# Chunk-1 seat table for padding rows: its placement in the tensor and vector programs at trip k == 2, and its PSUM bank

A Trainium2 kernel in raw Bass, reviewed for correctness before it was run.

## The reference

~~~python
import numpy as np
import jax
import jax.numpy as jnp
def _softmax(x, axis=-1):
    return jax.nn.softmax(x, axis=axis)
def _gelu(x):
    return jax.nn.gelu(x, approximate=True)
def _silu(x):
    return jax.nn.silu(x)
def _sigmoid(x):
    return jax.nn.sigmoid(x)
def _layernorm(x, axis=-1, eps=1e-05):
    m = jnp.mean(x, axis=axis, keepdims=True)
    v = jnp.var(x, axis=axis, keepdims=True)
    return (x - m) / jnp.sqrt(v + eps)
def _scatter_add(tgt, idx, src, axis=0):
    return tgt.at[idx].add(src)
def _segment_sum(src, seg, n):
    return jax.ops.segment_sum(src, seg, n)
kernel_name = 'mk_vit_tower_cls_d1_tok_img2048_r4_cd61d4'
def setup_inputs(seed: int=0):
    np.random.seed(seed)
    _w = jnp.asarray
    def _rec_inputs():
        import jax
        import jax.numpy as jnp
        _rk = jax.random.key(seed)
        x = -0.00340659 + 1.00146 * jax.random.normal(jax.random.fold_in(_rk, 1), (16, 256, 64, 2), jnp.float32)
        cls_tok = 0.02 * jax.random.normal(jax.random.fold_in(_rk, 5), (1, 1, 512), jnp.float32)
        return (x, cls_tok)
    x, cls_tok = _rec_inputs()
    def _L0_tok_setup():
        import jax, jax.numpy as jnp
        import numpy as np
        CH, H, N, N_SSM, SEQ_L = (1, 256, 64, 256, 512)
        def _kernel(C_ri, log_dt, B_ri, inv_A_real, A_imag, L):
            C = C_ri[..., 0] + 1j * C_ri[..., 1]
            B = B_ri[..., 0] + 1j * B_ri[..., 1]
            A = -jnp.exp(inv_A_real) + 1j * A_imag
            rep = log_dt.shape[0] // inv_A_real.shape[0]
            B = jnp.tile(B, (rep, 1))
            A = jnp.tile(A, (rep, 1))
            dt = jnp.exp(log_dt)
            dtA = A * dt[:, None]
            Ct = B[None] * C / (1.0 - dtA / 2) * dt[:, None]
            dA = (1.0 + dtA / 2) / (1.0 - dtA / 2)
            dA_log = jnp.log(dA)
            l = jnp.arange(L, dtype=jnp.float32)
            V = jnp.exp(dA_log[:, :, None] * l)
            K = 2.0 * jnp.einsum('chn,hnl->chl', Ct, V).real
            return K
        key = jax.random.key(seed)
        ks = jax.random.split(key, 5)
        return {'C_ri': jax.random.normal(ks[0], (CH, H, N, 2), dtype=jnp.float32), 'log_dt': jax.random.normal(ks[1], (H,), dtype=jnp.float32), 'B_ri': jax.random.normal(ks[2], (N_SSM, N, 2), dtype=jnp.float32), 'inv_A_real': jax.random.normal(ks[3], (N_SSM, N), dtype=jnp.float32), 'A_imag': jax.random.normal(ks[4], (N_SSM, N), dtype=jnp.float32), 'L': SEQ_L}
    _L0_tok_all = _L0_tok_setup()
    _L0_tok_in = {k: v for k, v in _L0_tok_all.items() if k in ('log_dt', 'B_ri', 'inv_A_real', 'A_imag')}
    del _L0_tok_all
    def _L0_attn_setup():
        import jax, jax.numpy as jnp
        import numpy as np
        B, T, D, S = (8, 1024, 512, 128)
        def _layernorm(x, gamma, beta, eps=1e-05):
            mu = jnp.mean(x, axis=-1, keepdims=True)
            var = jnp.var(x, axis=-1, keepdims=True)
            return (x - mu) * jax.lax.rsqrt(var + eps) * gamma + beta
        key = jax.random.key(seed)
        ks = jax.random.split(key, 9)
        sd = 0.02
        return {'x': jax.random.normal(ks[0], (B, T, D), dtype=jnp.float32), 'gamma': jnp.ones((D,), dtype=jnp.float32), 'beta': jnp.zeros((D,), dtype=jnp.float32), 'W_in': jax.random.normal(ks[1], (D, 3 * S), dtype=jnp.float32) * sd, 'b_in': jnp.zeros((3 * S,), dtype=jnp.float32), 'W_out': jax.random.normal(ks[2], (S, D), dtype=jnp.float32) * sd, 'b_out': jnp.zeros((D,), dtype=jnp.float32), 'W_skip': jax.random.normal(ks[3], (D, D), dtype=jnp.float32) * sd, 'b_skip': jnp.zeros((D,), dtype=jnp.float32)}
    _L0_attn_all = _L0_attn_setup()
    _L0_attn_in = {k: v for k, v in _L0_attn_all.items() if k in ('gamma', 'beta', 'W_in', 'b_in', 'W_out', 'b_out', 'W_skip', 'b_skip')}
    del _L0_attn_all
    def _L0_ffn_setup():
        import jax, jax.numpy as jnp
        import numpy as np
        B, S, D = (4, 128, 512)
        E, K, H = (8, 2, 352)
        HS = 2 * 352
        ALPHA = 0.001
        W_SCALE = 0.02
        def _moe_forward(hidden_states, gate_w, w_gate, w_up, w_down, sw_gate, sw_up, sw_down):
            b, s, d = hidden_states.shape
            x = hidden_states.reshape(-1, d)
            T = x.shape[0]
            logits = x @ gate_w
            scores = jax.nn.softmax(logits, axis=-1)
            topk_w, topk_idx = jax.lax.top_k(scores, K)
            mask = jax.nn.one_hot(topk_idx, E, dtype=scores.dtype).sum(axis=1)
            ce = mask.mean(axis=0)
            Pi = scores.mean(axis=0)
            aux_loss = (Pi * ce * E).sum() * ALPHA
            comb = jnp.zeros((T, E), dtype=x.dtype)
            comb = comb.at[jnp.arange(T)[:, None], topk_idx].add(topk_w)
            g = jax.nn.silu(jnp.einsum('td,edh->teh', x, w_gate)) * jnp.einsum('td,edh->teh', x, w_up)
            routed = jnp.einsum('teh,ehd,te->td', g, w_down, comb)
            shared = jax.nn.silu(x @ sw_gate) * (x @ sw_up) @ sw_down
            out = (routed + shared).reshape(b, s, d)
            return (out, aux_loss)
        key = jax.random.key(seed)
        ks = jax.random.split(key, 8)
        rn = lambda k, sh: jax.random.normal(k, sh, dtype=jnp.float32)
        return {'hidden_states': rn(ks[0], (B, S, D)), 'gate_w': rn(ks[1], (D, E)) * W_SCALE, 'w_gate': rn(ks[2], (E, D, H)) * W_SCALE, 'w_up': rn(ks[3], (E, D, H)) * W_SCALE, 'w_down': rn(ks[4], (E, H, D)) * W_SCALE, 'sw_gate': rn(ks[5], (D, HS)) * W_SCALE, 'sw_up': rn(ks[6], (D, HS)) * W_SCALE, 'sw_down': rn(ks[7], (HS, D)) * W_SCALE}
    _L0_ffn_all = _L0_ffn_setup()
    _L0_ffn_in = {k: v for k, v in _L0_ffn_all.items() if k in ('gate_w', 'w_gate', 'w_up', 'w_down', 'sw_gate', 'sw_up', 'sw_down')}
    del _L0_ffn_all
    return {'x': x, 'cls_tok': cls_tok, 'L0_tok_log_dt': _L0_tok_in['log_dt'], 'L0_tok_B_ri': _L0_tok_in['B_ri'], 'L0_tok_inv_A_real': _L0_tok_in['inv_A_real'], 'L0_tok_A_imag': _L0_tok_in['A_imag'], 'L0_attn_gamma': _L0_attn_in['gamma'], 'L0_attn_beta': _L0_attn_in['beta'], 'L0_attn_W_in': _L0_attn_in['W_in'], 'L0_attn_b_in': _L0_attn_in['b_in'], 'L0_attn_W_out': _L0_attn_in['W_out'], 'L0_attn_b_out': _L0_attn_in['b_out'], 'L0_attn_W_skip': _L0_attn_in['W_skip'], 'L0_attn_b_skip': _L0_attn_in['b_skip'], 'L0_ffn_gate_w': _L0_ffn_in['gate_w'], 'L0_ffn_w_gate': _L0_ffn_in['w_gate'], 'L0_ffn_w_up': _L0_ffn_in['w_up'], 'L0_ffn_w_down': _L0_ffn_in['w_down'], 'L0_ffn_sw_gate': _L0_ffn_in['sw_gate'], 'L0_ffn_sw_up': _L0_ffn_in['sw_up'], 'L0_ffn_sw_down': _L0_ffn_in['sw_down']}
def reference(x, cls_tok, L0_tok_log_dt, L0_tok_B_ri, L0_tok_inv_A_real, L0_tok_A_imag, L0_attn_gamma, L0_attn_beta, L0_attn_W_in, L0_attn_b_in, L0_attn_W_out, L0_attn_b_out, L0_attn_W_skip, L0_attn_b_skip, L0_ffn_gate_w, L0_ffn_w_gate, L0_ffn_w_up, L0_ffn_w_down, L0_ffn_sw_gate, L0_ffn_sw_up, L0_ffn_sw_down):
    import jax
    import jax.numpy as jnp
    def _L0_tok_ref(C_ri, log_dt, B_ri, inv_A_real, A_imag, L):
        import jax, jax.numpy as jnp
        import numpy as np
        CH, H, N, N_SSM, SEQ_L = (1, 256, 64, 256, 512)
        def _kernel(C_ri, log_dt, B_ri, inv_A_real, A_imag, L):
            C = C_ri[..., 0] + 1j * C_ri[..., 1]
            B = B_ri[..., 0] + 1j * B_ri[..., 1]
            A = -jnp.exp(inv_A_real) + 1j * A_imag
            rep = log_dt.shape[0] // inv_A_real.shape[0]
            B = jnp.tile(B, (rep, 1))
            A = jnp.tile(A, (rep, 1))
            dt = jnp.exp(log_dt)
            dtA = A * dt[:, None]
            Ct = B[None] * C / (1.0 - dtA / 2) * dt[:, None]
            dA = (1.0 + dtA / 2) / (1.0 - dtA / 2)
            dA_log = jnp.log(dA)
            l = jnp.arange(L, dtype=jnp.float32)
            V = jnp.exp(dA_log[:, :, None] * l)
            K = 2.0 * jnp.einsum('chn,hnl->chl', Ct, V).real
            return K
        return _kernel(C_ri, log_dt, B_ri, inv_A_real, A_imag, L)
    def _L0_attn_ref(x, gamma, beta, W_in, b_in, W_out, b_out, W_skip, b_skip):
        import jax, jax.numpy as jnp
        import numpy as np
        B, T, D, S = (8, 1024, 512, 128)
        def _layernorm(x, gamma, beta, eps=1e-05):
            mu = jnp.mean(x, axis=-1, keepdims=True)
            var = jnp.var(x, axis=-1, keepdims=True)
            return (x - mu) * jax.lax.rsqrt(var + eps) * gamma + beta
        u = _layernorm(x, gamma, beta)
        gates = jnp.einsum('btd,de->bte', u, W_in) + b_in
        S_ = W_out.shape[0]
        delta, b_proj, c_proj = (gates[..., :S_], gates[..., S_:2 * S_], gates[..., 2 * S_:])
        alpha = jax.nn.sigmoid(delta)
        tc = jnp.tanh(c_proj)
        def step(h, inp):
            a_t, b_t, tc_t = inp
            h = (1.0 - a_t) * h + a_t * b_t
            return (h, h * tc_t)
        h0 = jnp.zeros((x.shape[0], S_), dtype=x.dtype)
        _, y = jax.lax.scan(step, h0, (alpha.transpose(1, 0, 2), b_proj.transpose(1, 0, 2), tc.transpose(1, 0, 2)))
        y = y.transpose(1, 0, 2)
        out = jnp.einsum('bts,sd->btd', y, W_out) + b_out
        out = out + jnp.einsum('btd,de->bte', x, W_skip) + b_skip
        return out
    def _L0_ffn_ref(hidden_states, gate_w, w_gate, w_up, w_down, sw_gate, sw_up, sw_down):
        import jax, jax.numpy as jnp
        import numpy as np
        B, S, D = (4, 128, 512)
        E, K, H = (8, 2, 352)
        HS = 2 * 352
        ALPHA = 0.001
        W_SCALE = 0.02
        def _moe_forward(hidden_states, gate_w, w_gate, w_up, w_down, sw_gate, sw_up, sw_down):
            b, s, d = hidden_states.shape
            x = hidden_states.reshape(-1, d)
            T = x.shape[0]
            logits = x @ gate_w
            scores = jax.nn.softmax(logits, axis=-1)
            topk_w, topk_idx = jax.lax.top_k(scores, K)
            mask = jax.nn.one_hot(topk_idx, E, dtype=scores.dtype).sum(axis=1)
            ce = mask.mean(axis=0)
            Pi = scores.mean(axis=0)
            aux_loss = (Pi * ce * E).sum() * ALPHA
            comb = jnp.zeros((T, E), dtype=x.dtype)
            comb = comb.at[jnp.arange(T)[:, None], topk_idx].add(topk_w)
            g = jax.nn.silu(jnp.einsum('td,edh->teh', x, w_gate)) * jnp.einsum('td,edh->teh', x, w_up)
            routed = jnp.einsum('teh,ehd,te->td', g, w_down, comb)
            shared = jax.nn.silu(x @ sw_gate) * (x @ sw_up) @ sw_down
            out = (routed + shared).reshape(b, s, d)
            return (out, aux_loss)
        out, _aux = _moe_forward(hidden_states, gate_w, w_gate, w_up, w_down, sw_gate, sw_up, sw_down)
        return out
    h = _L0_tok_ref(x, L0_tok_log_dt, L0_tok_B_ri, L0_tok_inv_A_real, L0_tok_A_imag, 512)
    h = jnp.concatenate([jnp.broadcast_to(cls_tok, (h.shape[0], 1, h.shape[2])), h], axis=1)
    h = h + _L0_attn_ref(_layernorm(h, axis=-1), L0_attn_gamma, L0_attn_beta, L0_attn_W_in, L0_attn_b_in, L0_attn_W_out, L0_attn_b_out, L0_attn_W_skip, L0_attn_b_skip)
    h = h + _L0_ffn_ref(_layernorm(h, axis=-1), L0_ffn_gate_w, L0_ffn_w_gate, L0_ffn_w_up, L0_ffn_w_down, L0_ffn_sw_gate, L0_ffn_sw_up, L0_ffn_sw_down)
    return h
_drawn_inputs = setup_inputs
def setup_inputs(seed=0):
    import zlib
    import numpy as np
    out = dict(_drawn_inputs(seed))
    spreads = {'L0_attn_gamma': (1.0, 0.6),
     'L0_attn_beta': (0.0, 0.8),
     'L0_attn_b_in': (0.0, 0.8),
     'L0_attn_b_out': (0.0, 0.1),
     'L0_attn_b_skip': (0.0, 0.1)}
    factors = {'L0_ffn_gate_w': 6.678,
     'L0_ffn_w_gate': 6.11,
     'L0_ffn_w_up': 5.955,
     'L0_ffn_w_down': 5.973,
     'L0_ffn_sw_gate': 8.0,
     'L0_ffn_sw_up': 8.0,
     'L0_ffn_sw_down': 8.0}
    for name, (base, spread) in spreads.items():
        noise = np.random.default_rng([zlib.crc32(name.encode()), seed]).standard_normal(out[name].shape)
        drawn = base * np.exp(spread * noise) if base else spread * noise
        out[name] = jnp.asarray(drawn.astype(out[name].dtype))
    for name, factor in factors.items():
        out[name] = (out[name] * factor).astype(out[name].dtype)
    return out
~~~

## The kernel before

This version deadlocked:

~~~text
DeadlockException: Deadlock detected!
simulate(): machine quiescent with 40 timeline(s) still parked — deadlock:
  core 0 I-10312: parked on SemWait { wait: SyncWait { sync_type: semaphore, id: 144, ant_name: Some("c_out"), wait_mode: sem_ge_imm, wait_value: Some(6), wait_reg: None }, receive_overhead_ns: 4 }
  core 0 I-11305: parked on SemWait { wait: SyncWait { sync_type: semaphore, id: 144, ant_name: Some("c_out"), wait_mode: sem_ge_imm, wait_value: Some(6), wait_reg: None }, receive_overhead_ns: 11 }
  core 0 I-1993: parked on SemWait { wait: SyncWait { sync_type: semaphore, id: 146, ant_name: Some("c_st3"), wait_mode: sem_ge_imm, wait_value: Some(6), wait_reg: None }, receive_overhead_ns: 8 }
  core 0 I-3688: parked on DeviceAcquire { device: Engine { engine: PE, component: WAIT_STAGE }, role: OTHER, parts: DeviceParts { mask: 65535, mode: 0 } }
  core 0 I-3688: parked on SemWait { wait: SyncWait { sync_type: semaphore, id: 179, ant_name: Some("c_qm"), wait_mode: sem_ge_imm, wait_value: Some(1), wait_reg: None }, receive_overhead_ns: 29 }
  core 0 I-3689: parked on DeviceAcquire { device: Engine { engine: PE, component: WAIT_STAGE }, role: OTHER, parts: DeviceParts { mask: 65535, mode: 0 } }
  core 0 I-3690: parked on DeviceAcquire { device: Engine { engine: PE, component: WAIT_STAGE }, role: OTHER, parts: DeviceParts { mask: 65535, mode: 0 } }
[cut]
~~~

Parts that the change does not touch are left out, as marked.

~~~python
import concourse.bass as bass
from concourse import mybir
from contextlib import ExitStack
F32 = mybir.dt.float32
F16 = mybir.dt.float16
I32 = mybir.dt.int32
ALU = mybir.AluOpType
ACT = mybir.ActivationFunctionType
AX = mybir.AxisListType
P = 128
B, T, N, D = 16, 256, 64, 512
S = 128
E, H = 8, 352
HS = 2 * H
EPS = 1e-5
KD = D // P
J = T // 2
NB = 8
NA = D // NB
TC = 16
JC = TC // 2
NCH = T // TC
TOK = B * TC
TILES = 1 + 2 * NCH
SHM = 5
SHT = HS - SHM * P
KH = (H + P - 1) // P
HK = [min(P, H - i * P) for i in range(KH)]
SW, SX, SY = 64.0, 256.0, 4.0
SXW = 1.0 / (SX * SW)
CAP = ((B * T + 1 + P - 1) // P + 1) * P
NSLOT = (2 * (B * T + 1) + E * (P - 1)) // P
ZERO = E * CAP
ZT = NSLOT - 2 * (B * T + 1) // P
DUMP = ZERO + ZT * P
NR = DUMP + 2 * P
UG = (KD // 2) * 2 * 2 * H
UD = KH * 2 * (D // 2)
UW = UG + UD
XW = 2 * D + 32
UNROLL = 8
PER_POOL, PER_DVE = 1, 49
# ... lines 43 to 48 left out
class Region:
    def __init__(self, ap):
        self.ap, self.at = ap, 0
    def take(self, shape, dt):
        n = (1 if dt == F16 else 2)
        for d in shape[1:]:
            n *= d
        v = self.ap[:, self.at:self.at + n]
        self.at += n
        if dt != F16:
# ... lines 59 to 87 left out
def vit_tower(nc, x, cls_tok, log_dt, b_ri, inv_a_real, a_imag, gamma, beta, w_in, b_in, w_out, b_out,
              w_skip, b_skip, gate_w, w_gate, w_up, w_down, sw_gate, sw_up, sw_down, out):
    top = ExitStack()
    def sem(name):
        return top.enter_context(nc.semaphore(name))
    def sb_in(stack):
        return lambda name, shape, dt: stack.enter_context(nc.sbuf_tensor(name, shape, dt))
    hs_d = nc.dram_tensor("h_tok", [NCH, NB, 2, P, NA], F32).ap()
    xs_d = nc.dram_tensor("x_slots", [NR, XW], F16).ap()
    out_rows = out.rearrange("b t d -> (b t) d")
    pads_d = nc.dram_tensor("pads", [E, 4, P, 16], I32).ap()
    w16_d = nc.dram_tensor("w_halves", [2 * E, P, UW], F16).ap()
    with top:
        keep = sb_in(top)
        psum = [top.enter_context(nc.psum_tensor(f"bank{i}", [P, D], F32)) for i in range(8)]
# ... lines 103 to 116 left out
        roti = keep("roti", [P, E], I32)
        qrow = keep("qrow", [P, P], F16)
        pads = keep("pads_s", [P, E, 16], I32)
        cab = keep("cab", [P, 2, 2], F16)
        wexp = keep("wexp", [P, 2 * E, UW], F16)
        low = Region(wexp[:, 0:E, :].rearrange("p u w -> p (u w)"))
# ... lines 123 to 128 left out
        wout = high.take([P, 2, D], F16)
        late = Region(high.ap[:, high.at:])
        x2T = high.take([P, 2, KD, TOK], F16)
        x3T = high.take([P, 2, KD, TOK], F16)
# ... lines 133 to 146 left out
        ph = low.take([P, 2, NB, J], F32)
        early = Region(low.ap[:, low.at:])
        et = low.take([P, 4, JC, NA], F32)
        pp = low.take([P, 2, JC, NB, B], F32)
        pt = low.take([P, 2, JC, NB, B], F32)
        ea = low.take([P, 2, JC, NA], F32)
        with ExitStack() as ph0:
# ... lines 154 to 173 left out
            NST = len(st)
# ... lines 175 to 243 left out
            def _(sp):
# ... lines 245 to 247 left out
                sp.dma_start(bj[:], b_ri.rearrange("(j t) n r -> j (t n) r", t=2)).then_inc(p_in, 16)
                sp.dma_start(gam[:], gamma.rearrange("(k p) -> p k", p=P), allow_slow_non_contiguous=True).then_inc(p_in, 16)
                sp.dma_start(bet[:], beta.rearrange("(k p) -> p k", p=P), allow_slow_non_contiguous=True).then_inc(p_in, 16)
                sp.dma_start(bin_[:], b_in.rearrange("(k p) -> p k", p=P), allow_slow_non_contiguous=True).then_inc(p_in, 16)
                sp.dma_start(bo[:, 0, :], b_out.rearrange("(a n) -> a n", a=1)).then_inc(p_in, 16)
                sp.dma_start(bo[:, 1, :], b_skip.rearrange("(a n) -> a n", a=1)).then_inc(p_in, 16)
# ... lines 254 to 256 left out
                none = xs_d[ZERO:ZERO + ZT * P, :].bitcast(I32).rearrange("(z p) w -> p z w", p=P)
                sp.dma_start(none[:, :, 0:D], zrow[:].bitcast(I32)[:, 0:D].rearrange("p (o w) -> p o w", o=1).broadcast_to([P, ZT, D])).then_inc(p_z, 16)
                sp.dma_start(none[:, :, D:D + 16], zt[:]).then_inc(p_z, 16)
                for i, (kind, src, n) in enumerate(jobs):
# ... lines 261 to 351 left out
            def _(v):
                ch = Chain(v, p_v)
                link = ch.link
                TT, TS, STT = nc.vector.tensor_tensor, nc.vector.tensor_scalar, nc.vector.scalar_tensor_tensor
# ... lines 356 to 370 left out
                w = lambda i: pw_[:, i, :]
                dtb = pw_[:, 0, 0:2].rearrange("p (t o) -> p t o", o=1).broadcast_to([P, 2, N])
                two = lambda ap: ap.rearrange("p (t n) -> p t n", t=2)
                link(TT(two(w(2)), two(w(1)), dtb, ALU.mult))
                link(TS(w(2), w(2), -0.5, None, ALU.mult))
# ... lines 376 to 403 left out
                def cmul(dst, a, b, n):
                    m = lambda i: mtmp[:, i].rearrange("p r (n j) -> p r n j", j=J)[:, :, 0:n, :]
                    for r in range(2):
                        w = b[:, r:r + 1].rearrange("p r (o j) -> p r o j", o=1).broadcast_to([P, 2, n, J])
                        (ch.do if r == 0 else link)(TT(m(r), a, w, ALU.mult))
                    ch.do(TT(dst[:, 0], m(0)[:, 0], m(1)[:, 1], ALU.subtract))
# ... lines 410 to 451 left out
                ch.do(nc.vector.memset(pads[:], 0))
                ch.do(nc.vector.tensor_copy(qrow[:], qi[:]))
                ch.do(nc.vector.tensor_copy(tokf[:, 12:12 + TILES - 1], toki[:, 1:TILES]))
                link(TS(tokf[:, 0:7], jn[:, 1:8], float(TC), None, ALU.mult))
                link(TT(tokf[:, 0:7], pcol[:].broadcast_to([P, 7]), tokf[:, 0:7], ALU.is_ge))
                link(nc.vector.tensor_reduce(c16, tokf[:, 0:7], AX.X, ALU.add))
                link(STT(crow, c16, -float(TC), pcol[:], ALU.mult, ALU.add))
                link(TS(crow, crow, 1.0, None, ALU.add))
                for i in range(2):
                    ch.do(TS(cab[:, i, 0:1], c16, 8.0 * i, None, ALU.add))
                    link(nc.vector.tensor_copy(cab[:, i, 1:2], crow))
                link(STT(crow, c16, float(T + 1 - TC), pcol[:], ALU.mult, ALU.add))
                link(TS(tok[:, 1:TILES], tokf[:, 12:12 + TILES - 1], crow, None, ALU.add))
# ... lines 465 to 472 left out
        mixed = Region(sb("mixed", [P, 8 * D], F16)[:])
        gated = Region(mixed.ap)
        hx = mixed.take([P, 2, D], F32)
        hc = mixed.take([P, 2, D], F32)
# ... lines 477 to 480 left out
        x2w = Region(sb("x2w", [P, 4 * D], F16)[:])
        results = Region(x2w.ap)
        x2r = x2w.take([P, 2, 2, D], F16)
        yo = [results.take([P, D], F32) for b in range(2)]
# ... lines 485 to 499 left out
        gates = Region(sb("gates", [P, 10 * TOK], F16)[:])
        compares = Region(gates.ap)
        turned = Region(gates.ap)
        gT2 += [turned.take([P, 2, KH, P], F16) for b in range(3)]
        th = gates.take([P, TOK], F32)
# ... lines 505 to 516 left out
        tokens = Region(sb("tokens", [P, 4 * JC * NA], F16)[:])
        chosen = Region(tokens.ap)
        hst = tokens.take([P, JC, 2, NA], F32)
        own = chosen.take([P, NSLOT, E], F32)
        jt = chosen.take([P, 6, NSLOT], F32)
        matches = Region(sb("matches", [P, E * P], F16)[:])
        counts = Region(matches.ap)
        ohq = matches.take([P, E, P], F16)
        cmp1 = counts.take([P, E, TILES], F32)
        pq = sb("pq", [P, 4, 2, E], F32)
        rb = sb("rb", [P, 2, E], F32)
        base = sb("base", [P, E], F32)
# ... lines 529 to 540 left out
        rows_in = Region(sb("rows_in", [P, 4 * HK2 * H + 2 * KH * (D // 2) + HK2 * 4 * H + KH * D], F16)[:])
        slots_in = Region(rows_in.ap)
        rgu = rows_in.take([P, 2, HK2, H], F32)
        rdn = rows_in.take([P, KH, D // 2], F32)
# ... lines 545 to 548 left out
        BX = [psum[0], psum[3]]
        BU = [psum[1], psum[2]]
        BD, BS, BY, BG, BB = psum[3], psum[4], psum[5], psum[6], psum[7]
# ... lines 552 to 604 left out
        LAST = NCH + 1
# ... lines 606 to 621 left out
        GB, UB, DB = psum[1], psum[2], psum[5]
# ... lines 623 to 626 left out
        c_ri = sem("c_ri")
        c_qm = sem("c_qm")
        c_qp = sem("c_qp")
        c_pd = sem("c_pd")
        c_pw = sem("c_pw")
# ... lines 632 to 663 left out
        AHEAD = UNROLL - 4
        turns = lambda i, b: (i - b % 4) * 4 + 16
        xcount = lambda i, b: (i - b) * (32 // UNROLL) + 32
        with nc.Block() as block:
            @block.sync
            def _(sp):
                w_g = w_gate.rearrange("e (s k p) n -> (e s) p k n", s=2, p=P)
                w_u = w_up.rearrange("e (s k p) n -> (e s) p k n", s=2, p=P)
                one = lambda ap, u: ap[bass.ds(u, 1)]
                def load_unit(u):
                    for g, w in enumerate((w_g, w_u)):
# ... lines 675 to 687 left out
                def body(k):
# ... lines 689 to 696 left out
                    elif k + 1 == 0:
                        sp.dma_start(hx[:, 0, :], cls_tok.rearrange("a b d -> (a b) d").broadcast_to([P, D])).then_inc(c_hx, 32)
                    if htok(k - 1):
                        sp.wait_ge(c_wl, k - 1)
# ... lines 701 to 703 left out
                    if isinstance(k, int) and k == NCH:
                        sp.wait_ge(c_ri, 1)
                        sp.wait_ge(c_pw, 64)
                        for e in range(E):
# ... lines 708 to 711 left out
                            sp.dma_start(xs_d[bass.ds(row, 3 * P), 0:2 * D].bitcast(I32).rearrange("(i p) w -> p i w", p=P),
                                         zrow[:, 0:2 * D].bitcast(I32).rearrange("p (o w) -> p o w", o=1).broadcast_to([P, 3, D])).then_inc(c_z, 16)
                    if isinstance(k, int) and k == LAST:
                        sp.wait_ge(c_wo, 32 * NCH)
# ... lines 716 to 757 left out
                for b in range(2):
                    sp.wait_ge(d_ys[b], 16 * ((NSLOT + 1 - b) // 2))
                sp.dma_start(out[1:B, 0, :], out[0:1, 0, :].broadcast_to([B - 1, D])).then_inc(d_cl, 16)
                sp.wait_ge(d_cl, 16)
            @block.gpsimd
            def _(gp):
# ... lines 764 to 768 left out
                TT, TS = nc.gpsimd.tensor_tensor, nc.gpsimd.tensor_scalar
# ... lines 770 to 772 left out
                def body(k):
# ... lines 774 to 778 left out
                    if has(k - 1):
# ... lines 780 to 788 left out
                        for i in range(tiles(n)):
                            for c in range(2):
                                nc.gpsimd.indirect_dma_start(
                                    out=xs_d.bitcast(I32), out_offset=bass.IndirectOffsetOnAxis(ap=sl[:, i, c:c + 1], axis=0),
                                    in_=x3w[:, i, :].bitcast(I32), in_offset=None,
                                ).then_inc(c_sca, 32 // tiles(n))
# ... lines 795 to 809 left out
                def add_rows(i, b):
                    gp.wait_ge(d_ye, i + 1)
                    apart(gp, d_seg)
                    for h in range(2):
# ... lines 814 to 818 left out
                        apart(gp, d_seg)
                    nc.gpsimd.indirect_dma_start(out=out_rows, out_offset=bass.IndirectOffsetOnAxis(ap=ext[b][:, E:E + 1].bitcast(I32), axis=0),
                                                 in_=yo[b % 2][:], in_offset=None, compute_op=ALU.add).then_inc(d_ys[b % 2], 16)
                def combine(i, b):
# ... lines 823 to 829 left out
            def _(pe):
                MM = nc.tensor.matmul
                def split3(dst, stat_of, mov_of, steps):
                    last = None
                    parts = [(0, 0), (0, 1), (1, 0)]
                    for s_, step in enumerate(steps):
                        for a, b in parts:
                            last = MM(dst, stat_of(step, a), mov_of(step, b),
                                      start=(s_ == 0 and a + b == 0), stop=(s_ == len(steps) - 1 and a == 1))
                    return last
                def transposes(bank, rows):
                    for h in range(2):
                        for c in range(KD):
                            last = nc.tensor.transpose(bank[:].bitcast(F16)[:, (h * KD + c) * P:(h * KD + c + 1) * P],
                                                       rows[:, h, c * P:(c + 1) * P], ident16[:])
                    return last
                def features(k):
# ... lines 847 to 850 left out
                    for j in range(JC):
                        for f in range(2):
                            for t in range(2):
                                q = slice(t * N, (t + 1) * N)
                                last = MM(BU[t][:, j * NA:(j + 1) * NA], pp[q, f, j].rearrange("p b c -> p (b c)"),
                                          ea[q, f, j, :], start=(f == 0), stop=(f == 1))
                                if j == JC - 1 and f == 1:
# ... lines 858 to 867 left out
                def body(k):
                    if has(k - 1):
# ... lines 870 to 872 left out
                        for m in range(SHM + 1):
                            at_least(pe, c_gm, n * 6 + m - 1)
                            bank = BU[m % 2]
                            if m < SHM:
                                for g in range(2):
                                    c0 = g * SHM * P + m * P
                                    last = split3(bank[:, g * TOK:g * TOK + w], lambda s_, a: wsgu[:, s_, a, c0:c0 + P],
                                                  lambda s_, b: x3T[:, b, s_, 0:w], range(KD))
                            else:
                                last = split3(bank[:, 0:w], lambda s_, a: wsgu[:, s_, a, 2 * SHM * P:2 * HS],
                                              lambda s_, b: x3T[:, b, s_, 0:w], range(KD))
                            last.then_inc(c_up, 1)
                            if m == 3:
                                pe.wait_ge(c_m, n + 1)
                                MM(BS[:, 256:256 + 2 * E], tri[:], m16[:].rearrange("p i e -> p (i e)"), start=True, stop=True)
                                MM(BS[:, 288:288 + 2 * E], ones16[:], m16[:].rearrange("p i e -> p (i e)"),
                                   start=True, stop=True).then_inc(c_rk, 1)
                    def project(i):
                        n = k
# ... lines 892 to 897 left out
                        split3(BS[:], lambda s_, a: x2T[:, a, s_, t], lambda s_, b: wskip[:, s_, b, :], range(KD))
                        MM(BY[:], yT[:, 0, t], wout[:, 0, :], start=True, stop=False)
                        MM(BY[:], yT[:, 0, t], wout[:, 1, :], start=False, stop=False)
                        MM(BY[:], yT[:, 1, t], wout[:, 0, :], start=False, stop=False)
                        MM(BY[:], ones_row[:], brow[:], start=False, stop=True).then_inc(c_out, 2 // tiles(n))
                    def shared_down(i):
                        n = k - 1
# ... lines 905 to 908 left out
                        for m in range(SHM):
                            for a, b in ((0, 0), (0, 1), (1, 0)):
                                MM(BD[:], gT[:, m, a, t], wsd[:, m, b, :], start=(m == 0 and a + b == 0), stop=False)
                        MM(BD[:], gT[:, SHM, 0, t], wsd[:, SHM, 0, :], start=False, stop=False)
                        last = MM(BD[:], gT[SHT:P, SHM, 0, t], wsd[SHT:P, SHM, 1, :], start=False, stop=True)
                        last.then_inc(c_dn, 2 // tiles(n))
                    if isinstance(k, int) and k == -1:
                        features(k)
                    if has(k):
                        project(0)
                    if has(k - 1):
                        shared_down(0)
                    if has(k + 1):
                        n = k + 1
                        pe.wait_ge(c_hi2, n + 1)
                        pe.wait_ge(c_lo2, n + 1)
                        at_least(pe, c_e3, n * 2 - 2)
                        at_least(pe, c_th, n)
                        for q in range(tiles(n)):
                            transposes((psum[0], BG)[q], x2r[:, q]).then_inc(c_t2, 2 // tiles(n))
                    if has(k - 1) and tiles(k - 1) == 2:
                        shared_down(1)
                    if isinstance(k, int) and k == 2:
                        for i in range(2):
                            pe.wait_ge(c_qm, i + 1)
                            for e in range(E):
                                last = MM(BB[:, (i * E + e) * 2:(i * E + e) * 2 + 2], ohq[:, e, :], cab[:, i, :], start=True, stop=True)
                            last.then_inc(c_qp, 1)
                    if has(k) and tiles(k) == 2:
                        project(1)
                    if htok(k + 2) and not (isinstance(k, int) and k == -1):
                        features(k)
                    if has(k):
                        rows3(k, 0)
                    for m in range(3):
                        if has(k + 1):
                            n, w = k + 1, cols(k + 1)
                            if m == 0:
                                pe.wait_ge(c_e2, (n + 1) * 2)
                            dst = (BG[:, 0:w], BB[:, 0:w], BG[:, TOK:TOK + w])[m]
                            last = split3(dst, lambda s_, a: win[:, s_, a, m * S:(m + 1) * S],
                                          lambda s_, b: x2T[:, b, s_, 0:w], range(KD))
                            if m == 2:
                                last.then_inc(c_gt, 1)
                        if m == 1 and has(k) and tiles(k) == 2:
                            rows3(k, 1)
                    if has(k):
                        n = k
                        pe.wait_ge(c_e3, (n + 1) * 2)
                        for i in range(tiles(n)):
                            t = slice(i * P, (i + 1) * P)
                            last = split3(BS[:, i * E:(i + 1) * E], lambda s_, a: x3T[:, a, s_, t],
                                          lambda s_, b: gw[:, s_, b, :], range(KD))
                        last.then_inc(c_rt, 1)
                pe.wait_ge(c_cst, 2)
                iterate(pe, body)
                def gate_up(i, b, unit):
                    pe.wait_ge(d_xl[b], xcount(i, b))
                    at_least(pe, d_gf, i)
                    for c in range(KD):
                        for a, w in ((0, 0), (0, 1), (1, 0)):
                            u, o = bass.ds(unit + c // 2, 1), (c % 2 * 2 + w) * 2 * H
                            s_, e_ = (c == 0 and a + w == 0), (c == KD - 1 and a == 1)
                            MM(GB[:, 0:H], xT[b][:, a, c, :], wexp[:, u, o:o + H], start=s_, stop=e_)
                            last = MM(UB[:, 0:H], xT[b][:, a, c, :], wexp[:, u, o + H:o + 2 * H], start=s_, stop=e_)
                    last.then_inc(d_gu, 1)
                def down(i, b, unit):
                    pe.wait_ge(d_tr[b % 4], turns(i, b))
                    at_least(pe, d_ye, i)
                    for c in range(KH):
                        for a, w in ((0, 0), (0, 1), (1, 0)):
                            o = UG + (c * 2 + w) * (D // 2)
                            last = MM(DB[:], gT2[b % 4][0:HK[c], a, c, :], wexp[0:HK[c], bass.ds(unit, 2), o:o + D // 2],
                                      start=(c == 0 and a + w == 0), stop=(c == KH - 1 and a == 1))
                    last.then_inc(d_dn, 1)
                def unit_of(i):
# ... lines 985 to 1003 left out
            def _(act):
                A = nc.scalar.activation
# ... lines 1006 to 1107 left out
            def _(v):
                ch = Chain(v, c_v)
                link = ch.link
                TT, TS, STT = nc.vector.tensor_tensor, nc.vector.tensor_scalar, nc.vector.scalar_tensor_tensor
                RED = nc.vector.tensor_reduce
                def tok_e(n, part):
                    j = bass.ds((n - 1) * JC, JC)
                    shape = [P, JC, NB, NB]
                    gq = lambda r: pg[:, r, :, j].rearrange("p q (j o) -> p j q o", o=1).broadcast_to(shape)
                    er = lambda r: pet[:, r, j, :].rearrange("p j (o r) -> p j o r", o=1).broadcast_to(shape)
                    o = lambda t: t.rearrange("p j (q r) -> p j q r", r=NB)
                    if part < 4:
# ... lines 1120 to 1128 left out
                def tok_p(n, f):
                    if f < 4:
                        j = bass.ds((n - 1) * JC, JC)
                        shape = [P, JC, NB, B]
                        c_, h_ = ((0, 0), (1, 1), (0, 1), (1, 0))[f]
                        cc = cT[:, c_, j, :].rearrange("p j (o c) -> p j o c", o=1).broadcast_to(shape)
                        hh = ph[:, h_, :, j].rearrange("p b (j o) -> p j b o", o=1).broadcast_to(shape)
                        if f == 0:
                            at_least(v, c_tokm, (n - 1) * 2)
# ... lines 1138 to 1162 left out
                def choose(n):
                    nt = tiles(n)
                    r = lambda i: rt[:, i, 0:nt, :]
                    q = lambda i: rm[:, i, 0:nt]
                    wide = lambda i: rm[:, i, 0:nt].rearrange("p (i o) -> p i o", o=1).broadcast_to([P, nt, E])
                    f = lambda ap: ap.rearrange("p i e -> p (i e)")
                    v.wait_ge(c_rt, n + 1)
                    link(TS(f(r(0)), BS[:, 0:nt * E], SXW, None, ALU.mult))
# ... lines 1171 to 1181 left out
                        link(TS(oh[:, :, 0, :], oh[:, :, 0, :], mask0[:, 0:1], None, ALU.mult))
                    TT(m16[:, 0:nt, :], oh[:, 0, 0:nt, :], oh[:, 1, 0:nt, :], ALU.add).then_inc(c_m, 1)
                def place(n):
                    nt = tiles(n)
                    v.wait_ge(c_rk, n + 1)
                    at_least(v, c_sca, n * 64)
                    if isinstance(n, int) and n == 1:
                        link(nc.vector.tensor_copy(rb[:, 0, :], run[:]))
                    for i in range(nt):
                        link(TT(rt[:, 2, i, :], BS[:, 256 + i * E:256 + (i + 1) * E], run[:], ALU.add))
                        link(TT(run[:], BS[:, 288 + i * E:288 + (i + 1) * E], run[:], ALU.add))
                    for c in range(2):
                        link(TT(rt[:, 3, 0:nt, :], oh[:, c, 0:nt, :], rt[:, 2, 0:nt, :], ALU.mult))
                        link(RED(rm[:, 4 + c, 0:nt], rt[:, 3, 0:nt, :], AX.X, ALU.add))
                    both = rm[:, 4:6, 0:nt].rearrange("p c i -> p i c")
                    if nt == 1:
                        link(TT(rm[:, 7, :], rm[:, 4:6, 0], dump_s[:], ALU.add))
                        nc.vector.tensor_copy(sl[:, 0, :], rm[:, 7, :]).then_inc(c_sl, 1)
                    else:
                        nc.vector.tensor_copy(sl[:], both).then_inc(c_sl, 1)
                def seats():
                    bank = lambda ap: ap.rearrange("p (e o) -> p e o", o=1).broadcast_to([P, E, P])
                    link(TT(rb[:, 1, :], run[:], rb[:, 0, :], ALU.subtract))
                    for i in range(2):
                        link(TT(pq[:, 0, i, :], rt[:, 2, i, :], rb[:, 0, :], ALU.subtract))
                        ch.do(TS(pq[:, 1, i, :], pq[:, 0, i, :], pcol[:], P - 1.0 - i * P, ALU.subtract, ALU.add))
                        link(STT(pq[:, 2, i, :], pq[:, 0, i, :], -1.0, rb[:, 1, :], ALU.mult, ALU.add))
                    link(TS(pq[:, 2], pq[:, 2], float(P - 1 - TOK), None, ALU.add))
                    ch.do(TT(pq[:, 2], pq[:, 2], pq[:, 1], ALU.subtract))
                    link(TT(pq[:, 3], oh[:, 0], oh[:, 1], ALU.add))
                    link(TT(pq[:, 2], pq[:, 2], pq[:, 3], ALU.mult))
                    link(TT(pq[:, 1], pq[:, 1], pq[:, 2], ALU.add))
                    for i in range(2):
                        at_least(v, c_qp, i)
                        TT(ohq[:], qrow[:].rearrange("p (o q) -> p o q", o=1).broadcast_to([P, E, P]), bank(pq[:, 1, i, :]),
                           ALU.is_equal).then_inc(c_qm, 1)
                    v.wait_ge(c_qp, 2)
                    sums = BB[:, 0:4 * E].rearrange("p (i e c) -> p i e c", i=2, c=2)
                    ch.do(nc.vector.tensor_copy(pq[:, 0:2].rearrange("p i c e -> p i e c"), sums))
                    ch.sync()
                    link(TT(pq[:, 0], pq[:, 0], pq[:, 1], ALU.add))
                    STT(pads[:, :, E], pq[:, 0, 0, :], float(T + 1), pq[:, 0, 1, :], ALU.mult, ALU.add).then_inc(c_pd, 1)
                def scan(n):
                    w = cols(n)
                    nb = w // TC
                    v.wait_ge(c_th, n + 1)
                    ch.do(TS(om[:, 0:w], th[:, 0:w], -0.5, 0.5, ALU.mult, ALU.add))
                    ch.do(TS(al[:, 0:w], th[:, 0:w], 0.5, 0.5, ALU.mult, ALU.add))
                    link(TS(bb[:, 0:w], BB[:, 0:w], SXW, cb[:, 1:2], ALU.mult, ALU.add))
                    link(TT(bb[:, 0:w], bb[:, 0:w], al[:, 0:w], ALU.mult))
                    first = lambda t: t[:, 0:w].rearrange("p (c t) -> p c t", t=TC)[:, :, 0]
                    link(TT(fix[:, 0:nb], first(om), carry[:, 0:nb], ALU.mult))
                    link(TT(first(bb), first(bb), fix[:, 0:nb], ALU.add))
                    link(nc.vector.memset(first(om), 0.0))
                    link(nc.vector.tensor_tensor_scan(al[:, 0:w], om[:, 0:w], bb[:, 0:w], 0.0, ALU.mult, ALU.add))
                    if nb < B:
                        link(nc.vector.tensor_copy(carry[:], al[:, 0:1].broadcast_to([P, B])))
                    else:
                        link(nc.vector.tensor_copy(carry[:], al[:, 0:w].rearrange("p (c t) -> p c t", t=TC)[:, :, TC - 1]))
# ... lines 1241 to 1249 left out
                def rows_lo(n, i):
                    nt = tiles(n)
                    v.wait_ge(c_hi3, n * 2 + (i + 1) * 2 // nt)
                    STT(x3r[:, i, 1, :], xf[:, i, :], SX, x3r[:, i, 0, :], ALU.mult, ALU.subtract).then_inc(c_lo3, 2 // nt)
                by_j = lambda ap: ap.rearrange("p (o e) -> p o e", o=1).broadcast_to([P, NSLOT, E])
                by_e = lambda ap: ap.rearrange("p (j o) -> p j o", o=1).broadcast_to([P, NSLOT, E])
                def table(part):
                    if part == 0:
                        e_by = lambda ap, n: ap.rearrange("p (e o) -> p e o", o=1).broadcast_to([P, E, n])
                        link(TT(used[:, 0, :], run[:], ecap[:], ALU.add))
                        link(TT(cmp1[:], e_by(used[:, 0, :], TILES), jf[:].rearrange("p (o j) -> p o j", o=1).broadcast_to([P, E, TILES]),
                                ALU.is_gt))
                        link(RED(used[:, 1, :], cmp1[:], AX.X, ALU.add))
# ... lines 1263 to 1284 left out
                def body(k):
# ... lines 1286 to 1310 left out
                    if htok(k + 2):
                        tokens_p(k, 0)
                    for m in range(5):
                        if has(k - 1):
                            glow(k - 1, m)
                            if m < 4:
                                gprod(k - 1, m + 2)
                            if m == 1:
                                place(k - 1)
                        if m == 0 and isinstance(k, int) and k == -1:
                            for f in range(5):
                                tok_e(1, f)
                        if m == 0 and has(k + 1):
                            stats2(k + 1)
                        if m == 0 and isinstance(k, int) and k == -1:
                            for f in range(6):
                                tok_p(1, f)
                        if m in (2, 3) and htok(k + 2):
                            tokens_p(k, m - 1)
                    if has(k - 1):
                        glow(k - 1, 5)
                    if isinstance(k, int) and k == NCH:
                        link(TT(used[:, 0, :], run[:], ecap[:], ALU.add))
                        link(TT(cmp1[:, :, 0:TILES - 1], used[:, 0, :].rearrange("p (e o) -> p e o", o=1).broadcast_to([P, E, TILES - 1]),
                                jf[:, 1:TILES].rearrange("p (o j) -> p o j", o=1).broadcast_to([P, E, TILES - 1]), ALU.is_ge))
                        link(RED(used[:, 1, :], cmp1[:, :, 0:TILES - 1], AX.X, ALU.add))
                        link(STT(roti[:], used[:, 1, :], -float(P), used[:, 0, :], ALU.mult, ALU.add))
                        nc.vector.tensor_copy(runi[:], run[:]).then_inc(c_ri, 1)
                    if isinstance(k, int) and k == LAST:
                        table(0)
                    if has(k + 1):
                        n, nt = k + 1, tiles(k + 1)
                        v.wait_ge(c_pw2, n + 1)
                        at_least(v, c_hi3, 2 * n - 2)
                        for i in range(nt):
                            last = TS(xf[:, i, :], hx[:, i, :], mv[:, 0, i, 0:1], inv2[:, 0, i:i + 1], ALU.subtract, ALU.mult)
                        last.then_inc(c_xf2, 1)
                        if htok(k + 2):
                            tokens_p(k, 3)
                        v.wait_ge(c_hi2, n + 1)
                        STT(x2r[:, 0:nt, 1, :], xf[:, 0:nt, :], SX, x2r[:, 0:nt, 0, :], ALU.mult, ALU.subtract).then_inc(c_lo2, 1)
                    for i in range(2):
                        if has(k - 1) and i < tiles(k - 1):
# ... lines 1354 to 1361 left out
                        if has(k) and i < tiles(k):
# ... lines 1363 to 1367 left out
                            link(STT(h2[:, i, :], BS[:], ir[:, i:i + 1], hc[:, i, :], ALU.mult, ALU.add))
                            STT(h2[:, i, :], BY[:], 1.0 / (SW * SY), h2[:, i, :], ALU.mult, ALU.add).then_inc(c_oev, 2 // nt)
                            v.wait_ge(c_oev, n * 2 + (i + 1) * 2 // nt)
                            link(nc.vector.bn_stats(stat[:, 1, i, :], h2[:, i, :]))
# ... lines 1372 to 1375 left out
                        if htok(k + 2) and i == 0:
                            tokens_p(k, 5)
                        if htok(k + 3) and i == 1:
                            tok_e(k + 3, 0)
                        if has(k) and i < tiles(k):
                            normed(k, i)
                        if htok(k + 3) and i == 1:
                            tok_e(k + 3, 1)
                        if has(k) and i < tiles(k):
                            rows_lo(k, i)
                    if htok(k + 3):
                        for f in range(2, 5):
                            tok_e(k + 3, f)
                    if htok(k):
                        v.wait_ge(c_wh, k)
                        for g in range(2):
                            STT(hgu[:, :, 1, g * H:(g + 1) * H], rgu[:, g], SW, hgu[:, :, 0, g * H:(g + 1) * H], ALU.mult, ALU.subtract)
                        STT(hdn[:, 0:2, 1, :], rdn[:, 0:2, :], SW, hdn[:, 0:2, 0, :], ALU.mult, ALU.subtract)
                        STT(hdn[0:HK[2], 2, 1, :], rdn[0:HK[2], 2, :], SW, hdn[0:HK[2], 2, 0, :], ALU.mult,
                            ALU.subtract).then_inc(c_wl, 1)
                    if isinstance(k, int) and k == 2:
                        seats()
                    if has(k + 1):
                        link(STT(irt[:], inv2[:, 0, :], SXW, inv2[:, 1, :], ALU.mult, ALU.mult))
                        link(TT(ir[:], irt[:], var2[:, 0, :], ALU.mult))
                        scan(k + 1)
                ch.do(nc.vector.memset(carry[:], 0.0))
                ch.sync()
                nc.vector.memset(hdn[HK[2]:P, 2, :, :], 0.0).then_inc(c_cst, 1)
                nc.vector.memset(m16[:], 0.0).then_inc(c_cst, 1)
                v.wait_ge(c_cst, 2)
                iterate(v, body, ch, PER_DVE)
                table(2)
                def weigh(i, b):
                    v.wait_ge(d_xl[b], xcount(i, b))
                    at_least(v, d_ex, i - 1)
                    RED(lmax[:, b % 2:b % 2 + 1], ext[b][:, 0:E], AX.X, ALU.max).then_inc(d_mx, 1)
                    v.wait_ge(d_mx, i + 1)
                    TS(ld[:, b % 2, :], ext[b][:, 0:E], lmax[:, b % 2:b % 2 + 1], None, ALU.subtract).then_inc(d_ld, 1)
                def weight(i, b):
                    v.wait_ge(d_ex, i + 1)
                    TT(ex[:, b % 2, 1:2, :], ex[:, b % 2, 0:1, :], own[:, bass.ds(i, 1), :], ALU.mult).then_inc(d_se, 1)
                    v.wait_ge(d_se, i + 1)
# ... lines 1419 to 1445 left out
_INS = ["x", "cls_tok", "L0_tok_log_dt", "L0_tok_B_ri", "L0_tok_inv_A_real", "L0_tok_A_imag", "L0_attn_gamma", "L0_attn_beta",
        "L0_attn_W_in", "L0_attn_b_in", "L0_attn_W_out", "L0_attn_b_out", "L0_attn_W_skip", "L0_attn_b_skip", "L0_ffn_gate_w",
        "L0_ffn_w_gate", "L0_ffn_w_up", "L0_ffn_w_down", "L0_ffn_sw_gate", "L0_ffn_sw_up", "L0_ffn_sw_down"]
def kernel(**inputs):
# ... lines 1450 to 1455 left out
    for name in _INS:
        a = _np.ascontiguousarray(inputs[name])
        arrays["in_" + name] = a
        args.append(nc.dram_tensor("in_" + name, a.shape, _mybir.dt.from_np(a.dtype), kind="ExternalInput").ap())
    out = nc.dram_tensor("out", (B, T + 1, D), F32, kind="ExternalOutput").ap()
# ... lines 1461 to 1464 left out
~~~

## The change

Each expert's padding slots need distinct output rows, so the kernel builds a table that gives every slot position the row of one chunk-1 token. The vector engine makes one-hot seat matrices and the tensor engine multiplies them by `cab`, which holds each token's batch and row. The version computes the seats and the first one-hot early in trip 2 (`seats`). It runs the matmuls at the end of the tensor engine's trip 2 into `BY`, then makes the second one-hot and collects the sums in `seated`, just before `scan(3)`.

~~~diff
--- before.py
+++ after.py
@@ -927,14 +927,8 @@
                         for q in range(tiles(n)):
                             transposes((psum[0], BG)[q], x2r[:, q]).then_inc(c_t2, 2 // tiles(n))
                     if has(k - 1) and tiles(k - 1) == 2:
                         shared_down(1)
-                    if isinstance(k, int) and k == 2:
-                        for i in range(2):
-                            pe.wait_ge(c_qm, i + 1)
-                            for e in range(E):
-                                last = MM(BB[:, (i * E + e) * 2:(i * E + e) * 2 + 2], ohq[:, e, :], cab[:, i, :], start=True, stop=True)
-                            last.then_inc(c_qp, 1)
                     if has(k) and tiles(k) == 2:
                         project(1)
                     if htok(k + 2) and not (isinstance(k, int) and k == -1):
                         features(k)
@@ -959,8 +953,14 @@
                             t = slice(i * P, (i + 1) * P)
                             last = split3(BS[:, i * E:(i + 1) * E], lambda s_, a: x3T[:, a, s_, t],
                                           lambda s_, b: gw[:, s_, b, :], range(KD))
                         last.then_inc(c_rt, 1)
+                    if isinstance(k, int) and k == 2:
+                        for i in range(2):
+                            pe.wait_ge(c_qm, i + 1)
+                            for e in range(E):
+                                last = MM(BY[:, (i * E + e) * 2:(i * E + e) * 2 + 2], ohq[:, e, :], cab[:, i, :], start=True, stop=True)
+                            last.then_inc(c_qp, 1)
                 pe.wait_ge(c_cst, 2)
                 iterate(pe, body)
                 def gate_up(i, b, unit):
                     pe.wait_ge(d_xl[b], xcount(i, b))
@@ -1199,9 +1199,8 @@
                         nc.vector.tensor_copy(sl[:, 0, :], rm[:, 7, :]).then_inc(c_sl, 1)
                     else:
                         nc.vector.tensor_copy(sl[:], both).then_inc(c_sl, 1)
                 def seats():
-                    bank = lambda ap: ap.rearrange("p (e o) -> p e o", o=1).broadcast_to([P, E, P])
                     link(TT(rb[:, 1, :], run[:], rb[:, 0, :], ALU.subtract))
                     for i in range(2):
                         link(TT(pq[:, 0, i, :], rt[:, 2, i, :], rb[:, 0, :], ALU.subtract))
                         ch.do(TS(pq[:, 1, i, :], pq[:, 0, i, :], pcol[:], P - 1.0 - i * P, ALU.subtract, ALU.add))
@@ -1210,14 +1209,17 @@
                     ch.do(TT(pq[:, 2], pq[:, 2], pq[:, 1], ALU.subtract))
                     link(TT(pq[:, 3], oh[:, 0], oh[:, 1], ALU.add))
                     link(TT(pq[:, 2], pq[:, 2], pq[:, 3], ALU.mult))
                     link(TT(pq[:, 1], pq[:, 1], pq[:, 2], ALU.add))
-                    for i in range(2):
-                        at_least(v, c_qp, i)
-                        TT(ohq[:], qrow[:].rearrange("p (o q) -> p o q", o=1).broadcast_to([P, E, P]), bank(pq[:, 1, i, :]),
+                    seat(0)
+                def seat(i):
+                    at_least(v, c_qp, i)
+                    TT(ohq[:], qrow[:].rearrange("p (o q) -> p o q", o=1).broadcast_to([P, E, P]), pq[:, 1, i, :].rearrange("p (e o) -> p e o", o=1).broadcast_to([P, E, P]),
                            ALU.is_equal).then_inc(c_qm, 1)
+                def seated():
+                    seat(1)
                     v.wait_ge(c_qp, 2)
-                    sums = BB[:, 0:4 * E].rearrange("p (i e c) -> p i e c", i=2, c=2)
+                    sums = BY[:, 0:4 * E].rearrange("p (i e c) -> p i e c", i=2, c=2)
                     ch.do(nc.vector.tensor_copy(pq[:, 0:2].rearrange("p i c e -> p i e c"), sums))
                     ch.sync()
                     link(TT(pq[:, 0], pq[:, 0], pq[:, 1], ALU.add))
                     STT(pads[:, :, E], pq[:, 0, 0, :], float(T + 1), pq[:, 0, 1, :], ALU.mult, ALU.add).then_inc(c_pd, 1)
@@ -1328,8 +1330,10 @@
                         if m in (2, 3) and htok(k + 2):
                             tokens_p(k, m - 1)
                     if has(k - 1):
                         glow(k - 1, 5)
+                    if isinstance(k, int) and k == 2:
+                        seats()
                     if isinstance(k, int) and k == NCH:
                         link(TT(used[:, 0, :], run[:], ecap[:], ALU.add))
                         link(TT(cmp1[:, :, 0:TILES - 1], used[:, 0, :].rearrange("p (e o) -> p e o", o=1).broadcast_to([P, E, TILES - 1]),
                                 jf[:, 1:TILES].rearrange("p (o j) -> p o j", o=1).broadcast_to([P, E, TILES - 1]), ALU.is_ge))
@@ -1393,9 +1397,9 @@
                         STT(hdn[:, 0:2, 1, :], rdn[:, 0:2, :], SW, hdn[:, 0:2, 0, :], ALU.mult, ALU.subtract)
                         STT(hdn[0:HK[2], 2, 1, :], rdn[0:HK[2], 2, :], SW, hdn[0:HK[2], 2, 0, :], ALU.mult,
                             ALU.subtract).then_inc(c_wl, 1)
                     if isinstance(k, int) and k == 2:
-                        seats()
+                        seated()
                     if has(k + 1):
                         link(STT(irt[:], inv2[:, 0, :], SXW, inv2[:, 1, :], ALU.mult, ALU.mult))
                         link(TT(ir[:], irt[:], var2[:, 0, :], ALU.mult))
                         scan(k + 1)
~~~

## The check

The check is the build for the chip, then a run in the instruction-level simulator with its race detector on. The run must end, and the outputs must be finite and agree with the reference within bounds. The ways it can end:

A. it passes
B. a data race: two accesses to the same memory (SBUF, PSUM or DRAM) that nothing orders, a PSUM bank conflict among them
C. a semaphore race: a wait that different increments can meet, or an increment or clear that is not ordered with a wait and can change what the wait sees
D. deadlock or hang: instructions wait on each other for ever, whether the build finds the cycle, the simulator stops, or the run times out
E. NaN or inf turns up in an output or on the way
F. wrong values: finite, but they differ from the reference by more than the check allows
G. a read of memory that was never written or still holds another tile's data, or an access out of bounds
H. the build refuses the kernel: no space, an operand or instruction that the hardware rules do not allow, or a check of the builder such as low-precision accumulation
I. the chip stops the program with an error

## The review, before the run

**Progress (old failure).** The tensor engine used to wait for `c_qm` before `project(1)`, while the vector engine raised it only after consuming `project(1)`; the parked waits on `c_out` >= 6 fit that. Now `seat(0)` runs right after `glow(k - 1, 5)`. Its guard is `at_least(v, c_qp, 0)`, which asks for nothing. `pe.wait_ge(c_qm, 1)` comes after the trip's `c_rt`.

`seat(1)` waits for `c_qp` >= 1. To reach that increment the tensor engine needs:
- `c_lo2` and `c_hi2` of chunk 3,
- `features`, fed by `tokens_p`,
- `rows3(2, 0)` and `rows3(2, 1)`,
- `c_e2` >= 8 and `c_e3` >= 6.

The vector work among these precedes `seated()` in trip 2. Only `scan(3)` follows it, and the tensor engine does not need that until `project(0)` of trip 3. The scalar engine's order is hidden. A cycle would need it to wait for `scan(3)` before evacuating `rows3(2, 1)`, which is unlikely.

**Semaphores.** `c_qm` and `c_qp` each go 0, 1, 2 in strict alternation: `seat(0)`, eight matmuls, `seat(1)`, eight matmuls, then `v.wait_ge(c_qp, 2)`. No wait can be met by a different increment. Both sites are integer-only trips, so `PER_DVE` is unaffected.

**`BY`, first direction.** `project(1)` of chunk 2 writes it and the vector engine reads it in the `STT` that raises `c_oev`. The new matmuls wait only on `c_qm`, and value 1 is raised before that read. The order comes indirectly. The vector engine waits for `c_oev`, then runs `normed` and `rows_lo` (`c_lo3`). `rows3(2, 1)` must wait for those rows, and `pe.wait_ge(c_e3, (n + 1) * 2)` follows it. So the read is finished.

**`BY`, second direction.** `project(0)` of trip 3 rewrites the bank. It needs `yT` of chunk 3, produced after `scan(3)`. The copy of `sums` is closed by `ch.sync()` before `scan(3)` starts.

**Why not `BB`.** At the end of trip 2 `BB` holds the gate projection of chunk 3 that `scan` reads. Using `BY` avoids overwriting it.

**PSUM flags.** Sixteen single matmuls with `start=True` share one bank. The Trainium skill's PSUM page says such a start clears written bits over the bank but leaves the data. None accumulates, so earlier columns survive; `BS` already uses this pattern.

**`ohq` and `pq`.** The second one-hot overwrites `ohq` only after `c_qp` >= 1, when its eight readers are done. The copy into `pq[:, 0:2]` follows `c_qp` >= 2, which implies both reads of `pq[:, 1]` ended. `cmp1` shares the storage but is written only from `k == NCH` on.

**Moving `seats` earlier.** It reads `rt[:, 2]`, `run` and `rb[:, 0]`, all left by `place(1)` at `m == 1` of the same trip, and `oh` from the earlier choice. Every dependent step is linked.

**Values.** If `tri` is strict, a non-member with g - r non-members before it gets seat 127 - (g - r). A member gets cnt - r - 129. With cnt = 140, 116 non-members fill 127 down to 12 and members fill 11 down to 0. With cnt <= 128 members are negative and match nothing. Each seat is filled once; both halves are summed. Row = 257 * b + 1 + t, at most 3871, exact in F32. The batch and row entries are small integers, exact in F16.

**Shapes and build.** The output is [128, 2], the stationary operand [128, 128] and the moving one [128, 2], all from partition 0. `sums` is (i, e, c), matching column `(i * E + e) * 2`. The old version reached the simulator with the same operand forms.

**Least trust.** The indirect ordering on `BY` rests on the hidden waits of `rows3` and `project`. The later path (`pads_d`, `c_pw`, the rotated fill at `k == NCH`, and the final scatter-add) was not reached by the old run either, so a race or wrong value there would appear first now. The visible parts agree: `roti` is the count modulo 128, and four copies of 128 rows cover 384 rows from any start.

A 0.62, B 0.12, C 0.02, D 0.10, E 0.01, F 0.08, G 0.03, H 0.01, I 0.01

Forecast: A

## The result

The version passed the check. It also gave the right result on a Trainium2 chip.

## Why

**Earlier deadlock, in code order.** In the old tensor program of trip 2, `project(0)`, both `shared_down` calls and the transposes came first. Then came `pe.wait_ge(c_qm, i + 1)`, and `project(1)` only after that. In the old vector program of the same trip, the loop that consumes `project(0)` and `project(1)` came first, and `seats()`, the only source of `c_qm`, came after it.

Chunks 0 and 1 raise `c_out` by two each and `project(0)` of chunk 2 makes it 5. The parked waits for `c_out` >= 6 therefore need `project(1)`, which sat behind the parked `c_qm` >= 1. Each side held what the other waited for.

**What removes the cycle.** The sixteen matmuls now follow `last.then_inc(c_rt, 1)`, so `project(1)` no longer stands behind `c_qm`. The vector engine waits for `c_qp` only in `seated()`. By then it has raised `c_lo2` for chunk 3, consumed both projections and raised `c_lo3`. Beyond `seated()` itself, whose second one-hot waits for the first eight matmuls, what it still owes in that trip is `irt`, `ir` and `scan(3)`, and no visible wait in the rest of the tensor engine's trip needs them.

A small slip would have restored a cycle: moving `seats()` early with both one-hots still inside. `at_least(v, c_qp, 1)` would then stand before the vector engine's `c_lo2` increment. The tensor engine needs that increment at `pe.wait_ge(c_lo2, n + 1)`, before it can reach the `c_qp` increment (not run).

**Bank.** At the tail of trip 2, `BB[:, 0:w]` holds the `m == 1` projection of chunk 3, which `scan` reads. Moving the matmuls without changing the bank would have overwritten its first 32 columns and given wrong values (not run). `BY` is free there:
- Its last reader, the `STT` on `BY[:]` with `c_oev`, precedes `normed` and `rows_lo`.
- The tensor engine passes `pe.wait_ge(c_e3, (n + 1) * 2)` before the new matmuls.
- In the other direction, `ch.do(nc.vector.tensor_copy(...))` and `ch.sync()` come before `scan(3)`, whose result feeds the `yT` that `project(0)` of chunk 3 multiplies.

**Shared operand.** `ohq` is one buffer used twice. `seat(1)` waits for `c_qp` >= 1, raised by the last of the first eight matmuls. Dropping that wait would let the second one-hot overwrite a stationary operand still in use (not run). The sums overwrite `pq[:, 0:2]` only after `c_qp` >= 2, so both compares against `pq[:, 1]` are done.

**Numbers.** With tri strict, g the token's index in the chunk, r its rank and cnt the expert's count, a non-member gets 127 - (g - r). A member gets cnt - r - 129. Non-members fill 127 down to cnt - 128, and members fill cnt - 129 down to -128. All 256 values occur once, so each of 0 to 127 matches exactly one token. A product is one times an integer no larger than 16, and the largest row is 15 * 257 + 16 = 3871, so nothing rounds.

Sixteen `start=True` matmuls in one bank are safe. The Trainium skill's PSUM page says the first matmul of a group clears status bits, not data, and none of these accumulates.

**Not settled.** The waits inside `rows3` and `project` that complete the `BY` chain, and the scalar engine's order, are among the lines left out. The pass with the race detector on found no unordered access in that run; it does not show which lines give the order. No run separates the reordering from the early `seats()`. By the visible lines, moving the matmuls alone would already end the cycle (not run).

## On a chip

A simulator pass covers one run. The Trainium skill's PSUM page says that two engines on one bank and quadrant at once raise an error on the chip, so the orders around `BY` must hold under real timing too. Here the version also gave the right result on a Trainium2 chip, which closes the question for that run only.

## The review in hindsight

The forecast was right. The deciding step was to list what the tensor engine must pass in trip 2 before its first `c_qp` increment, then to check that the vector work among these precedes `seated()`. The second was to see that the first `c_qm` is raised before the `STT` that reads `BY`. The semaphore alone therefore does not protect the bank, and the order has to come from another wait: by the review's chain, the hidden one in `rows3(2, 1)` on the rows that `rows_lo` writes, with the `c_e3` wait after it.

There are two real weaknesses. "Only `scan(3)` follows it" is not exact: `irt` and `ir` are also computed after `seated()`. In the lines shown they feed vector work, so the conclusion stands as far as those lines go. And the scalar engine was closed with "which is unlikely", which is a guess; the lines that would settle it are left out, and the review did say the order is hidden.

The seat formula was checked on cnt = 140 and for negative members. The general statement, that the 256 values from 127 to -128 occur once each, would have closed it for every count.

## What to carry to other kernels

When a tensor-engine wait is moved to break a deadlock, list everything that engine must still pass before the increment the other side waits for, and check that the other engine supplies it earlier in its own program. A moved matmul also needs its PSUM bank checked afresh, because the bank that was free at the old place may hold live data at the new one. When the semaphore that starts a write is raised before the bank's last read, look for the other wait that orders the two.
